# A change to a kernel

A Trainium2 kernel in raw Bass. Each change is traced through the code before it is run; then its result is given, and at the end why.

## The inputs

The reference program's inputs, by name, type and shape:

~~~text
x: float32 [8, 64, 512]
ctx_768: float32 [8, 1601, 384]
L0_xattn_Wq: float32 [512, 512]
L0_xattn_bq: float32 [512]
L0_xattn_Wk: float32 [384, 512]
L0_xattn_bk: float32 [512]
L0_xattn_Wv: float32 [384, 512]
L0_xattn_bv: float32 [512]
L0_xattn_Wo: float32 [512, 512]
L0_xattn_bo: float32 [512]
L0_attn_Wq: float32 [512, 512]
L0_attn_Wkv: float32 [512, 128]
L0_attn_Wk: float32 [128, 512]
L0_attn_Wv: float32 [128, 0]
L0_attn_Wo: float32 [512, 512]
L0_attn_q_g: float32 [32]
L0_attn_k_g: float32 [32]
L0_ffn_router_w: float32 [512, 8]
L0_ffn_router_b: float32 [8]
L0_ffn_w1: float32 [8, 512, 2048]
L0_ffn_b1: float32 [8, 2048]
L0_ffn_w2: float32 [8, 2048, 512]
L0_ffn_b2: float32 [8, 512]
~~~

## The kernel

This version passes the check below. Parts that the changes do not touch are left out, as marked.

~~~python
from contextlib import ExitStack
import concourse.bass as bass
from concourse import mybir
ALU = mybir.AluOpType
ACT = mybir.ActivationFunctionType
AX = mybir.AxisListType
F32 = mybir.dt.float32
F32R = mybir.dt.float32r
U32 = mybir.dt.uint32
I32 = mybir.dt.int32
P = 128
BANK = 512
LN_EPS = 1e-5
def kernel_body(nc, x, ctx_t, wq, bq_t, wk, bk_t, wv, bv_t, wo, bo, router_w, router_b,
                                w1, b1_t, w2, b2, out):
    B, NQ, D = x.shape
    DC, NK = ctx_t.shape[1:]
    T = B * NQ
    TT = T // P
    KD = D // P
    KC = DC // P
    HEADS, HD = 16, D // 16
# ... lines 23 to 26 left out
    E, _, HID = w1.shape
# ... lines 28 to 30 left out
    CHUNKS = len(CHUNK_TILES)
# ... lines 32 to 34 left out
    KEYS_EVEN = [n + n % 2 for n in KEYS]
# ... lines 36 to 38 left out
    HALF = P // 2
# ... lines 40 to 45 left out
    BATCH_UNITS = 2 * HALF_UNITS
    PROJ_BANKS = 3
    assert HALF_UNITS % PROJ_BANKS == 0
# ... lines 49 to 57 stand in the diff
    xn_dram = nc.dram_tensor("xn_scratch", (T, D), F32, kind="Internal").ap()
    out_flat = out.rearrange("b q d -> (b q) d")
    x_rows = x.rearrange("b q d -> (b q) d").rearrange("(t p) d -> p t d", p=P)
    out_rows = out.rearrange("b q d -> (b q) d").rearrange("(t p) d -> p t d", p=P)
    ctx_view = ctx_t.rearrange("b (c p) n -> b p c n", p=P)
    with ExitStack() as stack:
        def sb(name, shape, dt, where=stack):
            return where.enter_context(nc.sbuf_tensor(name, shape, dt))
        def sem(name):
            return stack.enter_context(nc.semaphore(name))
        ps = stack.enter_context(nc.psum_tensor("ps", [P, 8, BANK], F32))
        SCORE_BANK, PROJ_BANK, PV_BANK = 0, 4, 7
        ident = sb("ident", [P, P], F32)
# ... lines 71 to 98 left out
        def place(name, shape, dt, where):
            n = 4
            for m in shape[1:]:
                n *= m
            used[0] += n
            return sb(name, shape, dt, where)
# ... lines 105 to 125 left out
        first, used[0] = ExitStack(), 0
# ... lines 127 to 135 left out
        q_out = place("q_out", [P, KD, T], F32, first)
        first.close()
        moe, used[0] = ExitStack(), 0
# ... lines 139 to 147 stand in the diff
        ot_lo = place("ot_lo", [P, KD, T], F32R, stage2)
        stage2.close()
        used[0] = at
        w_hi.append(place("w_hi1", [P, 2, 4, BANK], F32R, moe))
        w_lo.append(place("w_lo1", [P, 2, 4, BANK], F32R, moe))
        xn = place("xn", [P, TT, D], F32, moe)
        xt_hi = place("xt_hi", [P, KD, T], F32R, moe)
# ... lines 155 to 163 stand in the diff
        bo_bc = place("bo_bc", [P, D], F32, moe)
        stage2, at = ExitStack(), used[0]
        wo_raw = place("wo_raw", [P, KD, D], F32, stage2)
# ... lines 167 to 170 left out
        y_gated = place("y_gated", [P, BT, D], F32, moe)
# ... lines 172 to 175 left out
        b1_sb = place("b1_sb", [P, E, HT], F32, moe)
        rb_bc = place("rb_bc", [P, E], F32, moe)
        assert used[0] <= LOW + 4 * (6 * KC * KEYS_PAD + 4 * KC * D)
        b2_sb = place("b2_sb", [E, D], F32, moe)
        before = place("before", [P, P], F32, moe)
# ... lines 181 to 187 stand in the diff
        idx_next = sb("idx_next", [P, BT], U32, moe)
# ... lines 189 to 194 stand in the diff
        top = sb("top", [P, TT, 8], F32, moe)
        top_at = sb("top_at", [P, TT, 8], U32, moe)
        top_atf = sb("top_atf", [P, TT, 8], F32, moe)
        expert_no = sb("expert_no", [P, E], F32, moe)
# ... lines 199 to 206 left out
        gates_t = sb("gates_t", [E, T], F32, moe)
        block_no = sb("block_no", [P, TABLE], F32, moe)
        count_sb = sb("count_sb", [P, E], F32, moe)
        rank_e = sb("rank_e", [P, E, TT], F32, moe)
        some = sb("some", [P, E], F32, moe)
        PAD = E // 2
        sums = [sb(f"sums{i}", [P, PAD + E], F32, moe) for i in range(4)]
        past = sb("past", [P, TABLE, E], F32, moe)
        past_n = sb("past_n", [P, TABLE, E], F32, moe)
        owner = sb("owner", [P, TABLE], F32, moe)
        start = sb("start", [P, TABLE], F32, moe)
        start2 = sb("start2", [P, TABLE], F32, moe)
# ... lines 219 to 229 stand in the diff
        q_loaded, wo_loaded = sem("q_loaded"), sem("wo_loaded")
        x1_loaded, bo_loaded, small_loaded = sem("x1_loaded"), sem("bo_loaded"), sem("small_loaded")
        w1_loaded = [sem(f"w1_loaded{i}") for i in range(2)]
        w2_loaded = [sem(f"w2_loaded{i}") for i in range(2)]
        q_stored = sem("q_stored")
        zeroed, ident_ready, psum_zeroed = sem("zeroed"), sem("ident_ready"), sem("psum_zeroed")
        tables_ready = sem("tables_ready")
        wq_high, wq_split, wkv_high, wkv_split = sem("wq_high"), sem("wq_split"), sem("wkv_high"), sem("wkv_split")
        q_ready, q_done = sem("q_ready"), sem("q_done")
        var_ready, sd_ready, xn_ready = sem("var_ready"), sem("sd_ready"), sem("xn_ready")
        xt_ready, xt_high, xt_split = sem("xt_ready"), sem("xt_high"), sem("xt_split")
# ... lines 241 to 246 left out
        pv_free, spread_ready = sem("pv_free"), sem("spread_ready")
        pt_ready, pt_high, pt_split = sem("pt_ready"), sem("pt_high"), sem("pt_split")
        pv_ready, pv_taken = sem("pv_ready"), sem("pv_taken")
        wo_high, wo_split, ot_high, ot_split = sem("wo_high"), sem("wo_split"), sem("ot_high"), sem("ot_split")
        x1_product = sem("x1_product")
        rw_high, rw_split, numbers_ready = sem("rw_high"), sem("rw_split"), sem("numbers_ready")
        logits_product, negtop_ready, eg_ready = sem("logits_product"), sem("negtop_ready"), sem("eg_ready")
        logits_t_ready, logits_turned, counts_taken = sem("logits_t_ready"), sem("logits_turned"), sem("counts_taken")
        gates_ready, gates_turned, gates_t_ready = sem("gates_ready"), sem("gates_turned"), sem("gates_t_ready")
        b2_product = sem("b2_product")
# ... lines 257 to 268 stand in the diff
        KEY_UNITS = [0, 1]
        def unit_no(b, s, k):
# ... lines 271 to 277 left out
        PIECES = 2
        PIECE = 4 // PIECES
# ... lines 280 to 283 left out
        def units_of(s):
            half, c = (1 - s // CHUNKS) if s >= 0 else 0, s % CHUNKS
# ... lines 286 to 289 left out
        def first_queries(quad, copy):
            to = (quad + 2 * copy) % HPG
            return (slice(HD * quad, HD * (quad + 1)), slice(HD * to, HD * (to + 1)), slice(quad // 2, STEPS, 2),
# ... lines 293 to 312 stand in the diff
            return slice(PIECE * piece, PIECE * (piece + 1))
        def three_pass(pe, acc_ap, a_hi, a_lo, b_hi, b_lo, start, stop):
            pe.matmul(acc_ap, a_hi, b_hi, start=start, stop=False)
            pe.matmul(acc_ap, a_hi, b_lo, start=False, stop=False)
            return pe.matmul(acc_ap, a_lo, b_hi, start=False, stop=stop)
# ... lines 318 to 404 left out
        def _(pool):
# ... lines 406 to 438 left out
            def place_queries(b, g):
                for half in range(2):
                    for quad in range(HPG):
                        rows, cols = slice(HD * quad, HD * (quad + 1)), slice(NQ * (quad % 2), NQ * (quad % 2 + 1))
# ... lines 443 to 481 left out
            nc.gpsimd.tensor_tensor(rw_lo[:], rw_raw[:], rw_hi[:].bitcast(F32), ALU.subtract).then_inc(rw_split, 1)
# ... lines 483 to 486 left out
            nc.gpsimd.affine_select(out=before[:], in_=ones[:], compare_op=ALU.is_gt, fill=0.0, base=0,
                                    pattern=[[1, P]], channel_multiplier=-1).then_inc(numbers_ready, 1)
            nc.gpsimd.iota(token_no[:], pattern=[[P, TT]], base=0, channel_multiplier=1,
# ... lines 490 to 499 stand in the diff
                pool.wait_ge(idx_ready, b + 1)
# ... lines 501 to 508 stand in the diff
                pool.wait_ge(gate_set, b + 1)
                pool.wait_ge(rows_moved, moved)
                for u in range(BT):
                    pool.wait_ge(y_taken[u], y_taken_by(b + 1))
                    if u == 0:
# ... lines 514 to 524 stand in the diff
            moved, all_moved = pool.alloc_register("moved"), pool.alloc_register("all_moved")
            pool.reg_mov(moved, 32)
# ... lines 527 to 531 left out
            for i in range(2):
                pool.wait_ge(w1_loaded[i], 16 * (HG // 2 * blocks + 1))
                pool.wait_ge(w2_loaded[i], 16 * (HG // 2 * blocks + 1))
            pool.wait_ge(rows_moved, all_moved)
        @block.scalar
        def _(act):
# ... lines 538 to 549 left out
            def proj_high_part(unit, n, bank):
                kind, a, c = unit
                act.wait_ge(proj_ready, n + 1)
                if kind == "keys":
                    m = KEYS_EVEN[c]
                    for i in range(2):
                        rows = slice(i * HALF, (i + 1) * HALF)
# ... lines 557 to 563 left out
            def job_high(b, s, ks):
                for k in ks:
                    n = UNIT0[s % CHUNKS] + k
                    bank = PROJ_BANK + (n % PROJ_BANKS)
# ... lines 568 to 573 left out
            for c in range(CHUNKS):
                job_high(None, c, range(UNITS[c]))
                if c == 0:
# ... lines 577 to 579 left out
                    for copy in range(2):
                        for quad in range(HPG):
                            src, to, pairs, cols = first_queries(quad, copy)
# ... lines 583 to 588 left out
            def step(b, s, before, last=False):
                act.wait_ge(negmax_ready, STEPS * b + s + 1)
                w = KEY0[FULL]
                nc.scalar.activation(probs[:, 0:w].rearrange("p (c k) -> p c k", c=FULL),
                                     ps[:, SCORE_BANK:SCORE_BANK + FULL, 0:KEYS[0]], ACT.Exp,
                                     bias=negmax[:, 0:1], accum_out=rowsum[:, 0:1]).then_inc(exp_done, 1)
                nc.scalar.activation(probs[:, w:NK], ps[:, SCORE_BANK + FULL, 0:KEYS[FULL]], ACT.Exp,
                                     bias=negmax[:, 0:1], accum_out=rowsum[:, 1:2]).then_inc(exp_done, 1)
                has_job = not (last and s >= CHUNKS)
                if has_job:
                    job_high(b, s, range(EARLY))
                for c in range(CHUNKS):
                    act.wait_ge(pt_ready, CHUNKS * (STEPS * b + s) + c + 1)
                    n = CHUNK_TILES[c]
                    nc.scalar.copy(pt_mix[:, TILE0[c]:TILE0[c] + n, 0, :],
                                   ps[:, SCORE_BANK + c, 0:n * P].rearrange("p (t r) -> p t r", t=n)
                                   ).then_inc(pt_high, 1)
                if has_job:
                    job_high(b, s, range(EARLY, UNITS[s % CHUNKS]))
                if last and s == CHUNKS:
                    act.wait_ge(pv_free, frees(B - 1, 0))
                    context_high(slice(0, TILES_BEFORE * P))
                if last and s == CHUNKS + 1:
                    act.wait_ge(wo_loaded, 16)
                    nc.scalar.copy(wo_hi[:], wo_raw[:]).then_inc(wo_high, 1)
# ... lines 614 to 623 left out
            def w1_high_piece(group, piece, b=0):
                slot = group % 2
                if piece == 0:
                    act.wait_ge(w1_loaded[slot], 16 * (HG // 2 * b + group // 2 + 1))
                nc.scalar.copy(w_hi[slot][:, 0, piece_of(piece), :], w_raw[slot][:, 0, piece_of(piece), :]
                               ).then_inc(w1_high, 1)
            def w2_high_piece(group, piece, b=0):
                slot = group % 2
                if piece == 0:
                    act.wait_ge(w2_loaded[slot], 16 * (HG // 2 * b + group // 2 + 1))
                nc.scalar.copy(w_hi[slot][:, 1, piece_of(piece), :], w_raw[slot][:, 1, piece_of(piece), :]
                               ).then_inc(w2_high, 1)
# ... lines 636 to 643 left out
            for k in range(KD):
                act.wait_ge(xt_ready, KD + k + 1)
                nc.scalar.copy(xt_hi[:, k, :], ps[:, 4 + k, :]).then_inc(xt_high, 1)
# ... lines 647 to 650 left out
            for piece in range(PIECES):
                w1_high_piece(1, piece)
            act.wait_ge(table_ready, 1)
            blocks = act.value_load(table[0:1, TABLE:TABLE + 1], min_val=1, max_val=MAX_BLOCKS)
# ... lines 655 to 709 stand in the diff
            def step(ins):
                steps[0] += 1
                ins.then_inc(vector_step, 1)
                dve.wait_ge(vector_step, steps[0])
            def layernorm(src, dst, n):
# ... lines 715 to 717 left out
                nc.vector.tensor_scalar(ve[:], mv[:, :, 1], LN_EPS, None, ALU.add).then_inc(var_ready, 1)
# ... lines 719 to 750 left out
            def proj_low_part(unit, n, bank):
                kind, a, c = unit
                dve.wait_ge(proj_high, n + 1)
                if kind == "keys":
                    m = KEYS_EVEN[c]
                    cols = slice(KEY0[c], KEY0[c] + m)
                    for i in range(2):
                        rows, other = slice(i * HALF, (i + 1) * HALF), slice((1 - i) * HALF, (2 - i) * HALF)
# ... lines 759 to 880 left out
            def w1_low_piece(group, piece, b=0):
                slot = group % 2
                dve.wait_ge(w1_high, pieces_done(b, group, piece))
                nc.vector.tensor_tensor(w_lo[slot][:, 0, piece_of(piece), :], w_raw[slot][:, 0, piece_of(piece), :],
                                        w_hi[slot][:, 0, piece_of(piece), :].bitcast(F32),
                                        ALU.subtract).then_inc(w1_split, 1)
            def w2_low_piece(group, piece, b=0):
                slot = group % 2
                dve.wait_ge(w2_high, pieces_done(b, group, piece))
                nc.vector.tensor_tensor(w_lo[slot][:, 1, piece_of(piece), :], w_raw[slot][:, 1, piece_of(piece), :],
                                        w_hi[slot][:, 1, piece_of(piece), :].bitcast(F32),
                                        ALU.subtract).then_inc(w2_split, 1)
# ... lines 893 to 923 left out
            nc.vector.scalar_tensor_tensor(out=others[:], in0=keep[:], scalar=1.0,
                                           in1=from_end[:].rearrange("p (t o) -> p t o", o=1).broadcast_to([P, TT, E]),
                                           op0=ALU.subtract, op1=ALU.mult).then_inc(vector_step, 1)
# ... lines 927 to 933 left out
            for t in range(TT):
                last = nc.vector.tensor_scalar(gates[:, t, :], egk[:, t, :], ginv[:, t:t + 1], None, ALU.mult)
# ... lines 936 to 959 stand in the diff
                    dve.wait_ge(y_taken[u], y_taken_by(b))
                dve.wait_ge(rows_moved, 64 * b + 32)
                nc.vector.tensor_copy(idx_cur[:], idx_next[:])
                nc.vector.tensor_copy(gate_cur[:], gate_next[:]).then_inc(gate_set, 1)
# ... lines 964 to 982 stand in the diff
            take_rows(0)
# ... lines 984 to 991 stand in the diff
                                             ALU.add))
            blocks_to = sums[3][:, PAD:].rearrange("p (o e) -> p o e", o=1).broadcast_to([P, TABLE, E])
            blocks_of = sums[0][:, PAD:].rearrange("p (o e) -> p o e", o=1).broadcast_to([P, TABLE, E])
# ... lines 995 to 998 left out
            nc.vector.tensor_scalar(table_f[:, 0:TABLE], owner[:], float(E - 1), None, ALU.min)
            step(nc.vector.tensor_copy(table_f[:, TABLE:TABLE + 1], sums[3][:, PAD + E - 1:PAD + E]))
            nc.vector.tensor_copy(table[:], table_f[:]).then_inc(table_ready, 1)
# ... lines 1002 to 1085 stand in the diff
                pe.wait_ge(xn_ready, n)
                for k in range(KD):
                    for t in range(TT):
# ... lines 1089 to 1100 left out
            def project(unit, n, bank):
                kind, a, c = unit
                for k in range(KC):
                    if kind == "keys":
                        slot, m, cols = c % 2, KEYS_EVEN[c], slice(a * P, (a + 1) * P)
                        last = three_pass(pe, ps[:, bank, 0:m], wk_hi[:, k, cols], wk_lo[:, k, cols],
                                          ctx_hi[slot][:, k, 0:m], ctx_lo[slot][:, k, 0:m], k == 0, k == KC - 1)
                    else:
# ... lines 1109 to 1111 left out
                        cols = slice(c * w, (c + 1) * w)
# ... lines 1113 to 1222 left out
            for t in range(TT):
                last = pe.transpose(ps[0:E, 3, t * P:(t + 1) * P], gates[:, t, :], ident[:])
            last.then_inc(gates_turned, 1)
            def find_rows(b):
# ... lines 1227 to 1325 stand in the diff
    import numpy as _np
    import concourse.bacc as _bacc
# ... lines 1328 to 1354 left out
~~~

## The check

Each version is built for the chip and then run in the instruction-level simulator with its race detector on. The run must end, and the outputs must be finite and agree with the reference within bounds. A version can fail by a data race, a semaphore race, a deadlock, NaN or inf, wrong values, a read of memory that it has not written, or a refusal by the build. The simulator fills memory that was never written with NaN and refuses most reads of bytes that still belong to an earlier tile.

## Change 1, to the kernel above

~~~diff
--- before.py
+++ after.py
@@ -49,9 +49,12 @@
     HG = HID // (4 * P)
     HT = HID // P
     TOP_K = 2
-    BLOCK = 2 * P
-    BT = BLOCK // P
-    assert T <= 2 * BLOCK
+    REST = P // 4
+    BLOCK = P + REST
+    ROWS = (P, REST)
+    BT = len(ROWS)
+    MOST = -(-T // BLOCK)
+    assert TT == D // P
     MAX_BLOCKS = (TOP_K * T + (E - 1) * (BLOCK - 1)) // BLOCK + 1
     TABLE = MAX_BLOCKS + 1
     q_dram = nc.dram_tensor("q_scratch", (D, T), F32, kind="Internal").ap()
@@ -139,9 +142,9 @@
         w_raw = [None, place("w_raw1", [P, 2, 4, BANK], F32, moe)]
         w_hi = [place("w_hi0", [P, 2, 4, BANK], F32R, moe)]
         w_lo = [place("w_lo0", [P, 2, 4, BANK], F32R, moe)]
-        h_f32 = place("h_f32", [P, 2 * BLOCK], F32, moe)
-        h_hi = place("h_hi", [P, 2 * BLOCK], F32R, moe)
-        h_lo = place("h_lo", [P, 2 * BLOCK], F32R, moe)
+        h_part = place("h_part", [P, 2, BLOCK], F32, moe)
+        h_sum = place("h_sum", [P, 4, BLOCK], F32, moe)
+        h_mix = place("h_mix", [P, 4, 2, BLOCK], F32R, moe)
         stage2, at = ExitStack(), used[0]
         assert used[0] >= 4 * 2 * KT * D and used[0] + 4 * 2 * KD * T <= 4 * (2 * KT * D + STEPS // 2 * NKE)
         ot_hi = place("ot_hi", [P, KD, T], F32R, stage2)
@@ -155,9 +158,8 @@
         xt_lo = place("xt_lo", [P, KD, T], F32R, moe)
         sel = place("sel", [P, TT, BLOCK], F32R, moe)
         xg_raw = place("xg_raw", [P, BT, D], F32, moe)
-        xg_hi = place("xg_hi", [P, KD, BLOCK], F32R, moe)
-        xg_lo = place("xg_lo", [P, KD, BLOCK], F32R, moe)
-        h_pre = place("h_pre", [P, BANK], F32, moe)
+        xg_mix = place("xg_mix", [P, KD, 2, BLOCK], F32R, moe)
+        yt = place("yt", [P, KD, BLOCK], F32, moe)
         pad_to(LOW, "moe_pad", moe)
         acc = place("acc", [P, TT, D], F32, moe)
         w_raw[0] = place("w_raw0", [P, 2, 4, BANK], F32, moe)
@@ -181,7 +183,7 @@
         slot_no = place("slot_no", [P, BLOCK], F32, moe)
         b1_cur = sb("b1_cur", [P, 1, HT], F32, moe)
         token_no = sb("token_no", [P, TT], F32, moe)
-        who_e = sb("who_e", [P, E, TT, 4], F32R, moe)
+        gates_e = sb("gates_e", [P, E, TT, 2], F32R, moe)
         who = sb("who", [P, 1, TT, 4], F32R, moe)
         from_end = sb("from_end", [P, TT], F32, moe)
         others = sb("others", [P, TT, E], F32, moe)
@@ -189,6 +191,8 @@
         idx_cur = sb("idx_cur", [P, BT], U32, moe)
         gate_next = sb("gate_next", [P, BT], F32, moe)
         gate_cur = sb("gate_cur", [P, BT], F32, moe)
+        key_raw = sb("key_raw", [P, 1, TT], F32, moe)
+        key_wrap = sb("key_wrap", [P, 1, TT], F32, moe)
         key_cur = sb("key_cur", [P, 1, TT], F32, moe)
         logits_t = sb("logits_t", [E, T], F32, moe)
         logits = sb("logits", [P, TT, E], F32, moe)
@@ -219,11 +223,6 @@
         base = sb("base", [P, TABLE], F32, moe)
         table_f = sb("table_f", [P, TABLE + 1], F32, moe)
         table = sb("table", [P, TABLE + 1], I32, moe)
-        owned = sb("owned", [P, TABLE, E], F32, moe)
-        owned_n = sb("owned_n", [P, TABLE, E], F32, moe)
-        left = sb("left", [P, TABLE], F32, moe)
-        left2 = sb("left2", [P, TABLE], F32, moe)
-        wide = sb("wide", [P, TABLE], I32, moe)
         moe.close()
         x_loaded, wq_loaded, bias_loaded, wkv_loaded = sem("x_loaded"), sem("wq_loaded"), sem("bias_loaded"), sem("wkv_loaded")
         ctx_loaded = [sem(f"ctx_loaded{i}") for i in range(2)]
@@ -257,12 +256,13 @@
         counts_product, table_ready, keep_ready = sem("counts_product"), sem("table_ready"), sem("keep_ready")
         xn_stored, sums_stored, rows_moved = sem("xn_stored"), sem("sums_stored"), sem("rows_moved")
         idx_product, idx_ready, xg_turned = sem("idx_product"), sem("idx_ready"), sem("xg_turned")
-        wide_ready = sem("wide_ready")
+        rows_cleared = sem("rows_cleared")
         w1_high, w1_split, w2_high, w2_split = sem("w1_high"), sem("w1_split"), sem("w2_high"), sem("w2_split")
-        h_relu, b1_set, gate_set, key_set, sel_ready = sem("h_relu"), sem("b1_set"), sem("gate_set"), sem("key_set"), sem("sel_ready")
+        b1_set, gate_set, key_set, sel_ready = sem("b1_set"), sem("gate_set"), sem("key_set"), sem("sel_ready")
         xg_high, xg_low = sem("xg_high"), sem("xg_low")
-        h_ready, h_high, h_split = sem("h_ready"), sem("h_high"), sem("h_split")
-        y_ready = sem("y_ready")
+        h_ready, h_parted, h_summed = sem("h_ready"), sem("h_parted"), sem("h_summed")
+        h_high, h_split = sem("h_high"), sem("h_split")
+        y_product, y_summed, y_turned = sem("y_product"), sem("y_summed"), sem("y_turned")
         y_taken = [sem(f"y_taken{i}") for i in range(BT)]
         def job_no(b, s):
             return CHUNKS + STEPS * b + s
@@ -293,20 +293,16 @@
                     slice(NQ * (quad % 2), NQ * (quad % 2 + 1)))
         def x1_bank(t):
             return PROJ_BANK + t if t < TILES_BEFORE else t - TILES_BEFORE
-        def h_cols(c):
-            return slice(c % 2 * BLOCK, (c % 2 + 1) * BLOCK)
+        def hidden_bank(c):
+            return 6 + c % 2
+        HIDDEN_AHEAD = 2
+        FOUND = slice(480, 480 + 4 * BT)
         def rows_of(t):
             return P if t < KT - 1 else KLAST
-        def turned_bank(i):
-            return 3 if i < 2 else 6
-        def hidden_bank(g):
-            return 2 if g % 2 == 0 else 1
-        def b2_bank(t):
-            return (0, 1, 6, 7)[t]
         def rows_moved_by(b):
             return 64 * b + 64
         def y_taken_by(b):
-            return TT // BT + b
+            return 1 + b
         def pieces_done(b, group, piece):
             return PIECES * (HG * b + group) + piece + 1
         def piece_of(piece):
@@ -490,10 +486,11 @@
                            allow_small_or_imprecise_dtypes=True).then_inc(numbers_ready, 1)
             nc.gpsimd.iota(from_end[:], pattern=[[P, TT]], base=1 - T, channel_multiplier=1,
                            allow_small_or_imprecise_dtypes=True).then_inc(numbers_ready, 1)
+            nc.gpsimd.memset(gate_next[:], 0.0).then_inc(rows_cleared, 1)
+            nc.gpsimd.memset(idx_next[:].bitcast(F32), 0.0).then_inc(rows_cleared, 1)
             pool.wait_ge(numbers_ready, 6)
             for i in (0, 3):
-                last = nc.gpsimd.tensor_copy(who_e[:, :, :, i],
-                                             token_no[:].rearrange("p (o t) -> p o t", o=1).broadcast_to([P, E, TT]))
+                last = nc.gpsimd.tensor_copy(who[:, 0, :, i], token_no[:])
             last.then_inc(numbers_ready, 1)
             def gather_rows(b, moved=None):
                 pool.wait_ge(xn_stored, 16)
@@ -501,8 +498,8 @@
                 if moved is not None:
                     pool.reg_add(moved, moved, 32)
                 for u in range(BT):
-                    nc.gpsimd.indirect_dma_start(xg_raw[:, u, :], None, xn_dram,
-                                                 bass.IndirectOffsetOnAxis(idx_next[:, u:u + 1], 0),
+                    nc.gpsimd.indirect_dma_start(xg_raw[0:ROWS[u], u, :], None, xn_dram,
+                                                 bass.IndirectOffsetOnAxis(idx_next[0:ROWS[u], u:u + 1], 0),
                                                  bounds_check=T - 1).then_inc(rows_moved, 16)
             def add_rows(b, moved, all_moved):
                 pool.wait_ge(sums_stored, 16)
@@ -514,11 +511,10 @@
                         pool.reg_add(all_moved, all_moved, 64)
                     else:
                         pool.reg_add(moved, moved, 32)
-                    nc.gpsimd.indirect_dma_start(out_flat, bass.IndirectOffsetOnAxis(idx_cur[:, u:u + 1], 0),
-                                                 y_gated[:, u, :], None, bounds_check=T - 1, compute_op=ALU.add).then_inc(rows_moved, 16)
+                    nc.gpsimd.indirect_dma_start(out_flat, bass.IndirectOffsetOnAxis(idx_cur[0:ROWS[u], u:u + 1], 0),
+                                                 y_gated[0:ROWS[u], u, :], None, bounds_check=T - 1, compute_op=ALU.add).then_inc(rows_moved, 16)
             gather_rows(0)
-            for u in range(BT):
-                pool.wait_ge(y_taken[u], TT // BT)
+            pool.wait_ge(y_summed, TT)
             nc.gpsimd.dma_start(out_rows, acc[:]).then_inc(sums_stored, 16)
             pool.wait_ge(table_ready, 1)
             blocks = pool.value_load(table[0:1, TABLE:TABLE + 1], min_val=1, max_val=MAX_BLOCKS)
@@ -655,55 +651,50 @@
             def gathered_high(b):
                 for half in range(2):
                     act.wait_ge(xg_turned, 2 * b + half + 1)
-                    nc.scalar.copy(xg_hi[:, 2 * half:2 * half + 2, :],
-                                   ps[:, 4 + half, :].rearrange("p (k s) -> p k s", k=2)).then_inc(xg_high, 1)
+                    nc.scalar.copy(xg_mix[:, 2 * half:2 * half + 2, 0, :],
+                                   ps[:, 4 + half, 0:2 * BLOCK].rearrange("p (k s) -> p k s", k=2)).then_inc(xg_high, 1)
+            def low_term(b, c):
+                act.wait_ge(h_ready, HT * b + c + 1)
+                nc.scalar.activation(h_part[:, c % 2, :], ps[:, hidden_bank(c), BLOCK:2 * BLOCK], ACT.Identity,
+                                     bias=b1_cur[:, 0, c:c + 1]).then_inc(h_parted, 1)
+            def relu_high(b, c):
+                act.wait_ge(h_summed, HIDDEN_AHEAD + HT * b + c + 1)
+                nc.scalar.activation(h_mix[:, c % 4, 0, :], h_sum[:, c % 4, :], ACT.Relu).then_inc(h_high, 1)
+            def weight_high(b, c):
+                g, i = c // 4, c % 4
+                if i < 2:
+                    w1_high_piece(g + 1, i, b)
+                else:
+                    w2_high_piece(g + 1, i - 2, b)
             def gate_rows(b):
-                act.wait_ge(y_ready, BT * b + 1)
                 act.wait_ge(gate_set, b + 1)
                 act.wait_ge(rows_moved, rows_moved_by(b))
-                nc.scalar.activation(y_gated[:, 0, :], ps[:, 0, :], ACT.Identity, scale=gate_cur[:, 0:1]).then_inc(y_taken[0], 1)
+                for u in range(BT):
+                    act.wait_ge(y_turned, BT * b + u + 1)
+                    nc.scalar.activation(y_gated[0:ROWS[u], u, :], ps[0:ROWS[u], 4 + u, :], ACT.Identity,
+                                         scale=gate_cur[0:ROWS[u], u:u + 1]).then_inc(y_taken[u], 1)
             gathered_high(0)
-            act.wait_ge(wide_ready, 1)
+            act.wait_ge(b1_set, 1)
+            for c in range(HIDDEN_AHEAD):
+                low_term(0, c)
+                relu_high(0, c)
             with act.Fori(0, blocks) as b:
-                act.wait_ge(b1_set, b + 1)
-                is_wide = act.value_load(wide[0:1, bass.ds(b, 1)], min_val=0, max_val=1)
-                with act.If(is_wide > 0):
-                    for c in range(HT):
-                        act.wait_ge(h_ready, HT * b + c + 1)
-                        for h in (h_f32, h_hi):
-                            last = nc.scalar.activation(h[:, h_cols(c)], ps[:, 2 + c % 2, 0:BLOCK], ACT.Relu,
-                                                        bias=b1_cur[:, 0, c:c + 1])
-                        last.then_inc(h_high, 1)
-                        g = c // 4
-                        if c % 4 == 0 and g > 0:
-                            w1_high_piece(g + 1, 1, b)
-                        elif c % 4 == 1:
-                            w2_high_piece(g + 1, 0, b)
-                        elif c % 4 == 2:
-                            w2_high_piece(g + 1, 1, b)
-                        elif c % 4 == 3:
-                            w1_high_piece(g + 2, 0, b)
-                    w1_high_piece(HG + 1, 1, b)
-                    gathered_high(b + 1)
-                    gate_rows(b)
-                with act.Else():
-                    for g in range(HG):
-                        done = HT * b + 4 * g
-                        act.wait_ge(h_ready, done + 2)
-                        nc.scalar.copy(h_pre[:], ps[:, hidden_bank(g), :]).then_inc(h_high, 2)
-                        for piece in range(PIECES):
-                            w1_high_piece(g + 2, piece, b)
-                        act.wait_ge(h_ready, done + 4)
-                        for h in (h_f32, h_hi):
-                            for i in range(2):
-                                cols = slice(i * P, (i + 1) * P)
-                                last = nc.scalar.activation(h[:, cols], ps[:, turned_bank(i), cols], ACT.Relu,
-                                                            bias=b1_cur[:, 0, 4 * g + i:4 * g + i + 1])
-                        last.then_inc(h_high, 2)
-                        for piece in range(PIECES):
-                            w2_high_piece(g + 1, piece, b)
-                    gathered_high(b + 1)
-                    gate_rows(b)
+                for c in range(HIDDEN_AHEAD, HT):
+                    low_term(b, c)
+                    if c == HT - 1:
+                        relu_high(b, c)
+                        gathered_high(b + 1)
+                    weight_high(b, c)
+                    if c < HT - 1:
+                        relu_high(b, c)
+                act.wait_ge(b1_set, b + 2)
+                low_term(b + 1, 0)
+                weight_high(b + 1, 0)
+                relu_high(b + 1, 0)
+                gate_rows(b)
+                low_term(b + 1, 1)
+                weight_high(b + 1, 1)
+                relu_high(b + 1, 1)
         @block.vector
         def _(dve):
             steps = [0]
@@ -936,24 +927,33 @@
             last.then_inc(gates_ready, 1)
             dve.wait_ge(gates_ready, 1)
             by_expert = gates[:].rearrange("p t e -> p e t")
-            step(nc.vector.tensor_copy(who_e[:, :, :, 1], by_expert))
-            nc.vector.tensor_tensor(who_e[:, :, :, 2], by_expert, who_e[:, :, :, 1].bitcast(F32), ALU.subtract)
+            step(nc.vector.tensor_copy(gates_e[:, :, :, 0], by_expert))
+            nc.vector.tensor_tensor(gates_e[:, :, :, 1], by_expert, gates_e[:, :, :, 0].bitcast(F32), ALU.subtract)
             dve.wait_ge(numbers_ready, 7)
             dve.wait_ge(counts_product, 1)
             step(nc.vector.tensor_tensor(rank_e[:], ps[:, 2, 0:TT * E].rearrange("p (t e) -> p e t", t=TT),
                                          others[:].rearrange("p t e -> p e t"), ALU.add))
-            def select(b, ranks, first_rank, who_of):
-                nc.vector.tensor_copy(who[:], who_of)
-                nc.vector.tensor_scalar(key_cur[:], ranks, first_rank, None, ALU.subtract).then_inc(key_set, 1)
-                dve.wait_ge(key_set, b + 1)
+            def select(b, ranks, first_rank, gates_of):
+                nc.vector.scalar_tensor_tensor(out=who[:, 0, :, 1:3],
+                                               in0=ranks.rearrange("p o (t i) -> p (o t) i", i=1).broadcast_to([P, TT, 2]),
+                                               scalar=first_rank, in1=gates_of.bitcast(F32), op0=ALU.is_ge, op1=ALU.mult)
+                nc.vector.tensor_scalar(key_raw[:], ranks, first_rank, None, ALU.subtract).then_inc(key_set, 1)
+                dve.wait_ge(key_set, 3 * b + 1)
+                nc.vector.tensor_scalar(key_wrap[:], key_raw[:], 0.0, float(T), ALU.is_lt, ALU.mult).then_inc(key_set, 1)
+                dve.wait_ge(key_set, 3 * b + 2)
+                nc.vector.tensor_tensor(key_cur[:], key_raw[:], key_wrap[:], ALU.add).then_inc(key_set, 1)
+                dve.wait_ge(key_set, 3 * b + 3)
                 for t in range(TT):
                     last = nc.vector.tensor_scalar(sel[:, t, :], slot_no[:], key_cur[:, 0, t:t + 1], None, ALU.is_equal)
                 last.then_inc(sel_ready, 1)
             def take_rows(b):
                 dve.wait_ge(idx_product, b + 1)
-                found = ps[:, 7, 0:4 * BT].rearrange("p (u i) -> p u i", i=4)
-                nc.vector.tensor_copy(idx_next[:], found[:, :, 0])
-                nc.vector.tensor_reduce(gate_next[:], found[:, :, 1:3], AX.X, ALU.add).then_inc(idx_ready, 1)
+                for u in range(BT):
+                    n = ROWS[u]
+                    found = ps[0:n, 5, FOUND].rearrange("p (u i) -> p u i", i=4)[:, u:u + 1, :]
+                    nc.vector.tensor_copy(idx_next[0:n, u:u + 1], found[:, :, 0])
+                    last = nc.vector.tensor_reduce(gate_next[0:n, u:u + 1], found[:, :, 1:3], AX.X, ALU.add)
+                last.then_inc(idx_ready, 1)
             def rows_in_use(b):
                 dve.wait_ge(idx_ready, b + 1)
                 for u in range(BT):
@@ -964,19 +964,37 @@
             def gathered_low(b):
                 for half in range(2):
                     dve.wait_ge(xg_high, 2 * b + half + 1)
-                    nc.vector.tensor_tensor(xg_lo[:, 2 * half:2 * half + 2, :],
-                                            ps[:, 4 + half, :].rearrange("p (k s) -> p k s", k=2),
-                                            xg_hi[:, 2 * half:2 * half + 2, :].bitcast(F32), ALU.subtract
+                    nc.vector.tensor_tensor(xg_mix[:, 2 * half:2 * half + 2, 1, :],
+                                            ps[:, 4 + half, 0:2 * BLOCK].rearrange("p (k s) -> p k s", k=2),
+                                            xg_mix[:, 2 * half:2 * half + 2, 0, :].bitcast(F32), ALU.subtract
                                             ).then_inc(xg_low, 1)
-            def gate_rows(b):
-                dve.wait_ge(y_ready, BT * b + 2)
-                dve.wait_ge(gate_set, b + 1)
-                dve.wait_ge(rows_moved, rows_moved_by(b))
-                nc.vector.tensor_scalar(y_gated[:, 1, :], ps[:, 1, :], gate_cur[:, 1:2], None, ALU.mult).then_inc(y_taken[1], 1)
-            def no_rows(b):
-                dve.wait_ge(rows_moved, rows_moved_by(b))
-                nc.vector.memset(y_gated[:, 1, :], 0.0).then_inc(y_taken[1], 1)
-            select(0, rank_e[:, 0:1, :], 0.0, who_e[:, 0:1, :, :])
+            def take_bias(expert):
+                nc.vector.tensor_copy(b1_cur[:], b1_sb[:, expert, :]).then_inc(b1_set, 1)
+            def sum_hidden(b, c):
+                dve.wait_ge(h_parted, HT * b + c + 1)
+                nc.vector.tensor_tensor(h_sum[:, c % 4, :], ps[:, hidden_bank(c), 0:BLOCK], h_part[:, c % 2, :],
+                                        ALU.add).then_inc(h_summed, 1)
+            def relu_low(b, c):
+                dve.wait_ge(h_high, HT * b + c + 1)
+                nc.vector.scalar_tensor_tensor(out=h_mix[:, c % 4, 1, :], in0=h_sum[:, c % 4, :], scalar=0.0,
+                                               in1=h_mix[:, c % 4, 0, :].bitcast(F32), op0=ALU.max,
+                                               op1=ALU.subtract).then_inc(h_split, 1)
+            def weight_low(b, c):
+                g, i = c // 4, c % 4
+                if i < 2:
+                    w1_low_piece(g + 1, i, b)
+                else:
+                    w2_low_piece(g + 1, i - 2, b)
+            def sum_outputs(b):
+                for m in range(KD):
+                    dve.wait_ge(y_product, KD * b + m + 1)
+                    nc.vector.tensor_reduce(yt[:, m, :], ps[:, m, 0:2 * BLOCK].rearrange("p (i s) -> p s i", i=2),
+                                            AX.X, ALU.add).then_inc(y_summed, 1)
+            dve.wait_ge(rows_cleared, 2)
+            dve.sem_inc(h_summed, HIDDEN_AHEAD)
+            for u in range(BT):
+                dve.sem_inc(y_taken[u], 1)
+            select(0, rank_e[:, 0:1, :], 0.0, gates_e[:, 0, :, :])
             dve.wait_ge(gates_turned, 1)
             nc.vector.tensor_copy(gates_t[:], ps[0:E, 3, :]).then_inc(gates_t_ready, 1)
             step(nc.vector.tensor_copy(count_sb[:], ps[:, 2, TT * E:(TT + 1) * E]))
@@ -984,8 +1002,9 @@
             count = count_sb[:]
             step(nc.vector.tensor_scalar(some[:], count, 0.0, None, ALU.is_gt))
             step(nc.vector.memset(some[:, 0:1], 1.0))
-            step(nc.vector.scalar_tensor_tensor(out=sums[0][:, PAD:], in0=count, scalar=float(BLOCK), in1=some[:],
-                                                op0=ALU.is_gt, op1=ALU.add))
+            for i in range(1, MOST):
+                step(nc.vector.scalar_tensor_tensor(out=sums[0][:, PAD:], in0=count, scalar=float(i * BLOCK),
+                                                    in1=some[:] if i == 1 else sums[0][:, PAD:], op0=ALU.is_gt, op1=ALU.add))
             for i in range(3):
                 d = 1 << i
                 step(nc.vector.tensor_tensor(sums[i + 1][:, PAD:], sums[i][:, PAD:], sums[i][:, PAD - d:PAD - d + E],
@@ -1002,84 +1021,44 @@
             step(nc.vector.tensor_reduce(start[:], past_n[:], AX.X, ALU.add))
             step(nc.vector.tensor_tensor(start2[:], block_no[:], start[:], ALU.subtract))
             step(nc.vector.tensor_scalar(base[:], start2[:], float(BLOCK), None, ALU.mult))
-            step(nc.vector.tensor_tensor(owned[:], owner[:].rearrange("p (b o) -> p b o", o=1).broadcast_to([P, TABLE, E]),
-                                         expert_no[:].rearrange("p (o e) -> p o e", o=1).broadcast_to([P, TABLE, E]),
-                                         ALU.is_equal))
-            step(nc.vector.tensor_tensor(owned_n[:], owned[:],
-                                         count.rearrange("p (o e) -> p o e", o=1).broadcast_to([P, TABLE, E]), ALU.mult))
-            step(nc.vector.tensor_reduce(left[:], owned_n[:], AX.X, ALU.add))
-            step(nc.vector.tensor_tensor(left2[:], left[:], base[:], ALU.subtract))
-            nc.vector.tensor_scalar(wide[:], left2[:], float(P), None, ALU.is_gt).then_inc(wide_ready, 1)
             gathered_low(0)
-            for piece in range(PIECES):
-                w2_low_piece(0, piece)
+            take_bias(slice(0, 1))
+            sum_hidden(0, 0)
+            w2_low_piece(0, 0)
+            relu_low(0, 0)
             for t in range(TT):
                 dve.wait_ge(b2_product, t + 1)
-                nc.vector.tensor_tensor(acc[:, t, :], ps[:, b2_bank(t), :], acc[:, t, :], ALU.add).then_inc(y_taken[t % BT], 1)
+                nc.vector.tensor_tensor(acc[:, t, :], ps[:, t, :], acc[:, t, :], ALU.add).then_inc(y_summed, 1)
+            sum_hidden(0, 1)
+            w2_low_piece(0, 1)
+            relu_low(0, 1)
             dve.wait_ge(table_ready, 1)
-            dve.wait_ge(wide_ready, 1)
             blocks = dve.value_load(table[0:1, TABLE:TABLE + 1], min_val=1, max_val=MAX_BLOCKS)
             for piece in range(PIECES):
                 w1_low_piece(1, piece)
-            def select_next(b):
+            with dve.Fori(0, blocks) as b:
                 expert_next = dve.value_load(table[0:1, bass.ds(b + 1, 1)], min_val=0, max_val=E - 1)
-                select(b + 1, rank_e[:, bass.ds(expert_next, 1), :], base[:, bass.ds(b + 1, 1)],
-                       who_e[:, bass.ds(expert_next, 1), :, :])
-            with dve.Fori(0, blocks) as b:
-                expert = dve.value_load(table[0:1, bass.ds(b, 1)], min_val=0, max_val=E - 1)
-                nc.vector.tensor_copy(b1_cur[:], b1_sb[:, bass.ds(expert, 1), :]).then_inc(b1_set, 1)
-                is_wide = dve.value_load(wide[0:1, bass.ds(b, 1)], min_val=0, max_val=1)
-                with dve.If(is_wide > 0):
-                    for c in range(HT):
-                        cols = h_cols(c)
-                        dve.wait_ge(h_high, HT * b + c + 1)
-                        nc.vector.tensor_tensor(h_lo[:, cols], h_f32[:, cols], h_hi[:, cols].bitcast(F32),
-                                                ALU.subtract).then_inc(h_split, 1)
-                        g = (c - 1) // 4
-                        if c % 4 == 1 and g > 0:
-                            w1_low_piece(g + 1, 1, b)
-                        elif c % 4 == 2:
-                            w2_low_piece(g + 1, 0, b)
-                        elif c % 4 == 3:
-                            w2_low_piece(g + 1, 1, b)
-                        elif c % 4 == 0 and c > 0:
-                            w1_low_piece(g + 2, 0, b)
-                        if c == 4:
-                            rows_in_use(b)
-                            select_next(b)
-                        if c == HT // 2:
-                            take_rows(b + 1)
-                    w1_low_piece(HG + 1, 0, b)
-                    w1_low_piece(HG + 1, 1, b)
-                    dve.sem_inc(h_relu, HG)
-                    gathered_low(b + 1)
-                    gate_rows(b)
-                with dve.Else():
-                    for g in range(HG):
-                        if g > 0:
-                            for piece in range(PIECES):
-                                w2_low_piece(g, piece, b)
-                        if g == 1:
-                            rows_in_use(b)
-                            select_next(b)
-                        dve.wait_ge(h_ready, HT * b + 4 * g + 4)
-                        for h in (h_f32, h_hi):
-                            for i in range(2, 4):
-                                cols = slice(i * P, (i + 1) * P)
-                                last = nc.vector.tensor_scalar(h[:, cols], ps[:, turned_bank(i), cols],
-                                                               b1_cur[:, 0, 4 * g + i:4 * g + i + 1], 0.0, ALU.add, ALU.max)
-                        last.then_inc(h_relu, 1)
-                        dve.wait_ge(h_high, HT * b + 4 * g + 4)
-                        dve.wait_ge(h_relu, HG * b + g + 1)
-                        nc.vector.tensor_tensor(h_lo[:], h_f32[:], h_hi[:].bitcast(F32), ALU.subtract).then_inc(h_split, 4)
-                        if g == 1:
-                            take_rows(b + 1)
-                        for piece in range(PIECES):
-                            w1_low_piece(g + 2, piece, b)
-                    for piece in range(PIECES):
-                        w2_low_piece(HG, piece, b)
-                    no_rows(b)
-                    gathered_low(b + 1)
+                for c in range(HIDDEN_AHEAD, HT):
+                    sum_hidden(b, c)
+                    if c == HT - 1:
+                        relu_low(b, c)
+                        gathered_low(b + 1)
+                    weight_low(b, c)
+                    if c < HT - 1:
+                        relu_low(b, c)
+                    if c == 3:
+                        select(b + 1, rank_e[:, bass.ds(expert_next, 1), :], base[:, bass.ds(b + 1, 1)],
+                               gates_e[:, bass.ds(expert_next, 1), :, :].rearrange("p o t i -> p (o t) i"))
+                    if c == 7:
+                        rows_in_use(b)
+                        dve.wait_ge(gate_set, b + 1)
+                        take_rows(b + 1)
+                take_bias(bass.ds(expert_next, 1))
+                sum_outputs(b)
+                for c in range(HIDDEN_AHEAD):
+                    sum_hidden(b + 1, c)
+                    weight_low(b + 1, c)
+                    relu_low(b + 1, c)
         @block.tensor
         def _(pe):
             def turn(src, bank0, n):
@@ -1227,99 +1206,79 @@
                 pe.wait_ge(sel_ready, b + 1)
                 for u in range(BT):
                     for t in range(TT):
-                        last = pe.matmul(ps[:, 7, 4 * u:4 * u + 4], sel[:, t, u * P:(u + 1) * P], who[:, 0, t, :],
-                                         start=(t == 0), stop=(t == TT - 1))
+                        last = pe.matmul(ps[0:ROWS[u], 5, FOUND.start + 4 * u:FOUND.start + 4 * u + 4],
+                                         sel[:, t, u * P:u * P + ROWS[u]], who[:, 0, t, :], start=(t == 0), stop=(t == TT - 1))
                 last.then_inc(idx_product, 1)
             def turn_rows(b, moved):
                 pe.wait_ge(rows_moved, moved)
                 for half in range(2):
                     for k in range(2):
                         for u in range(BT):
-                            d = slice((2 * half + k) * P, (2 * half + k + 1) * P)
-                            last = pe.transpose(ps[:, 4 + half, k * BLOCK + u * P:k * BLOCK + (u + 1) * P],
-                                                xg_raw[:, u, d], ident[:])
+                            n, d = ROWS[u], slice((2 * half + k) * P, (2 * half + k + 1) * P)
+                            last = pe.transpose(ps[:, 4 + half, k * BLOCK + u * P:k * BLOCK + u * P + n],
+                                                xg_raw[0:n, u, d], ident[0:n, 0:n])
                     last.then_inc(xg_turned, 1)
+            def doubled(bank, hi, lo, mix, first, end):
+                both, high = ps[:, bank, 0:2 * BLOCK], ps[:, bank, 0:BLOCK]
+                pe.matmul(both.rearrange("p (i s) -> p i s", i=2), hi, mix, start=first, stop=False)
+                return pe.matmul(high, lo, mix[:, 0, :], start=False, stop=end)
             def hidden(b, c):
                 g, i = c // 4, c % 4
-                if c >= 2:
-                    pe.wait_ge(h_split, HT * b + c - 1)
+                pe.wait_ge(h_summed, HT * b + c + 1)
                 cols = slice(i * P, (i + 1) * P)
                 for k in range(KD):
                     if i == 0:
                         pe.wait_ge(w1_split, pieces_done(b, g, k // PIECE))
                     if c == 0:
                         pe.wait_ge(xg_low, 2 * b + k // 2 + 1)
-                    last = three_pass(pe, ps[:, 2 + c % 2, 0:BLOCK], w_hi[g % 2][:, 0, k, cols], w_lo[g % 2][:, 0, k, cols],
-                                      xg_hi[:, k, :], xg_lo[:, k, :], k == 0, k == KD - 1)
+                    last = doubled(hidden_bank(c), w_hi[g % 2][:, 0, k, cols], w_lo[g % 2][:, 0, k, cols], xg_mix[:, k, :, :],
+                                   k == 0, k == KD - 1)
                 last.then_inc(h_ready, 1)
-            def outputs(b, c, tiles):
+            def outputs(b, c):
                 g, i = c // 4, c % 4
                 pe.wait_ge(w2_split, pieces_done(b, g, i // PIECE))
                 pe.wait_ge(h_split, HT * b + c + 1)
-                for t in range(tiles):
+                for m in range(KD):
                     if c == 0:
-                        pe.wait_ge(y_taken[t], y_taken_by(b))
-                    first = c % 2 * BLOCK + t * P if tiles == BT else i * P
-                    rows = slice(first, first + P)
-                    last = three_pass(pe, ps[:, t, :], h_hi[:, rows], h_lo[:, rows],
-                                      w_hi[g % 2][:, 1, i, :], w_lo[g % 2][:, 1, i, :], c == 0, c == HT - 1)
+                        pe.wait_ge(y_summed, KD * b + m + 1)
+                    cols = slice(m * P, (m + 1) * P)
+                    last = doubled(m, w_hi[g % 2][:, 1, i, cols], w_lo[g % 2][:, 1, i, cols], h_mix[:, c % 4, :, :],
+                                   c == 0, c == HT - 1)
                     if c == HT - 1:
-                        last.then_inc(y_ready, 1 if t < tiles - 1 else BT - t)
+                        last.then_inc(y_product, 1)
+            def turn_outputs(b):
+                for u in range(BT):
+                    for m in range(KD):
+                        if u == 0:
+                            pe.wait_ge(y_summed, KD * (b + 1) + m + 1)
+                        last = pe.transpose(ps[0:ROWS[u], 4 + u, m * P:(m + 1) * P], yt[:, m, u * P:u * P + ROWS[u]], ident[:])
+                    last.then_inc(y_turned, 1)
             find_rows(0)
             pe.wait_ge(gates_t_ready, 1)
             for t in range(TT):
                 if t == 2:
                     turn_rows(0, 32)
                     pe.wait_ge(idx_ready, 1)
-                pe.matmul(ps[:, b2_bank(t), :], gates_t[:, t * P:(t + 1) * P], b2_sb[:], start=True,
+                pe.matmul(ps[:, t, :], gates_t[:, t * P:(t + 1) * P], b2_sb[:], start=True,
                           stop=True).then_inc(b2_product, 1)
+            for c in range(HIDDEN_AHEAD):
+                hidden(0, c)
             pe.wait_ge(table_ready, 1)
             blocks = pe.value_load(table[0:1, TABLE:TABLE + 1], min_val=1, max_val=MAX_BLOCKS)
-            pe.wait_ge(wide_ready, 1)
-            def wide_block(b):
-                hidden(b, 0)
-                for c in range(1, HT):
-                    hidden(b, c)
-                    if c == HT // 2:
+            with pe.Fori(0, blocks) as b:
+                for c in range(HT):
+                    if c + HIDDEN_AHEAD < HT:
+                        hidden(b, c + HIDDEN_AHEAD)
+                    if c == 4:
+                        pe.wait_ge(y_taken[1], y_taken_by(b))
                         find_rows(b + 1)
-                    outputs(b, c - 1, BT)
-                turn_rows(b + 1, rows_moved_by(b))
-                outputs(b, HT - 1, BT)
-            def hidden_group(b, g):
-                if g == 1:
-                    pe.wait_ge(y_taken[1], y_taken_by(b))
-                for k in range(KD):
-                    pe.wait_ge(w1_split, pieces_done(b, g, k // PIECE))
-                    if g == 0:
-                        pe.wait_ge(xg_low, 2 * b + k // 2 + 1)
-                    last = three_pass(pe, ps[:, hidden_bank(g), :], xg_hi[:, k, 0:P], xg_lo[:, k, 0:P], w_hi[g % 2][:, 0, k, :],
-                                      w_lo[g % 2][:, 0, k, :], k == 0, k == KD - 1)
-                last.then_inc(h_ready, 2)
-            def turn_hidden(b, g):
-                pe.wait_ge(h_high, HT * b + 4 * g + 2)
-                for i in range(4):
-                    cols = slice(i * P, (i + 1) * P)
-                    last = pe.transpose(ps[:, turned_bank(i), cols], h_pre[:, cols], ident[:])
-                last.then_inc(h_ready, 2)
-            def narrow_block(b):
-                hidden_group(b, 0)
-                turn_hidden(b, 0)
-                for g in range(1, HG):
-                    hidden_group(b, g)
-                    if g == 2:
-                        find_rows(b + 1)
-                    for i in range(4):
-                        outputs(b, 4 * (g - 1) + i, 1)
-                    turn_hidden(b, g)
-                turn_rows(b + 1, rows_moved_by(b))
-                for i in range(4):
-                    outputs(b, 4 * (HG - 1) + i, 1)
-            with pe.Fori(0, blocks) as b:
-                is_wide = pe.value_load(wide[0:1, bass.ds(b, 1)], min_val=0, max_val=1)
-                with pe.If(is_wide > 0):
-                    wide_block(b)
-                with pe.Else():
-                    narrow_block(b)
+                    if c == HT - 3:
+                        pe.wait_ge(y_taken[0], y_taken_by(b))
+                        turn_rows(b + 1, rows_moved_by(b))
+                    outputs(b, c)
+                hidden(b + 1, 0)
+                turn_outputs(b)
+                hidden(b + 1, 1)
 _INS = ["x", "ctx_t", "wq", "bq_t", "wk", "bk_t", "wv", "bv_t", "wo", "bo", "router_w", "router_b",
         "w1", "b1_t", "w2", "b2"]
 def kernel(**inputs):
~~~

### Trace

1. The diff, in order.
- Constants: BLOCK 256 to 160, ROWS=(128,32), BT=2, MOST. With D=T=512, TT=KD=4; `w1.shape` gives E=8. HT=4·HG, taken as 16.
- SBUF: `h_part`, `h_sum`, `h_mix`, `xg_mix` and `yt` replace `h_f32/h_hi/h_lo`, `xg_hi/xg_lo` and `h_pre`. `gates_e` replaces `who_e`; `key_raw` and `key_wrap` are new; the `wide` set goes.
- Semaphores: `rows_cleared`, `h_parted`, `h_summed`, `y_product`, `y_summed`, `y_turned` come; `h_relu`, `wide_ready`, `y_ready` go.
- PSUM: hidden in banks 6/7, outputs in 0-3, gathered rows in 4/5, found indices in bank 5 columns 480:488, turned outputs in 4/5.
- Pool: two memsets, direct copies into `who`, partial gathers and adds, a `y_summed` wait.
- Scalar, Vector, Tensor: one loop body without If, pipelined two hidden tiles ahead.

2. Space. The h tiles go from 6144 B to 1280+2560+5120=8960 B (+2816). `sel` is -1536, the xg pair 8192 to 5120 (-3072), `h_pre` to `yt` +512. Net before `pad_to(LOW)` is -1280. The stage2 assert sees used[0]=49152+8960=58112. Its lower side is easier. Its upper side needs 58112+16384=74496 <= 4096·KT + 2·STEPS·NKE, where 71680 fitted before. KT, STEPS and NKE are left out, so this cannot be totalled; it stays a small open risk.

3. Selection. The expression `(keep-1)*from_end` adds T-1-token to an unkept token. If the unprinted product counts kept tokens before it, ranks are a permutation of 0..511. Key = rank-base, plus 512 if negative. Does base 480 leave empty slots? Slots 0..31 take ranks 480..511 and slots 32..159 take ranks 0..127, all distinct. Their gates are zeroed by `op0=ALU.is_ge` against `first_rank`. Rows in one scatter stay unique, as the Trainium skill's DMA page demands for accumulate-add. The block count is 1 + [count>160] + [count>320] + [count>480], which covers 512. MAX_BLOCKS=2137//160+1=14 and TABLE=15, so b+1 is in range.

4. Same-engine hazards in `select`. `key_raw` is waited at 3b+1, `key_wrap` at 3b+2, `key_cur` at 3b+3. Three increments per call match. `who` columns 0 and 3 are written by Pool before `numbers_ready` 7, which Vector waits for. Rewriting columns 1:3 for b+1 follows `take_rows(b)`, which waited `idx_product`, so PE has finished reading. The sources in `gates_e` precede the `rank_e` step.

5. Unwritten bytes: rows 32..127 of column 1 in `idx_next` and `gate_next` are never produced by `take_rows`, yet `rows_in_use` copies whole tiles. Both are memset by Pool and `dve.wait_ge(rows_cleared, 2)` precedes. Gathers, gating and scatter use only `0:ROWS[u]`.

6. The `doubled` arithmetic: the first matmul fills 320 columns with hi·x_hi and hi·x_lo; the second adds lo·x_hi to 0:160. Could the second overwrite? `start=first` set bits on all 320 columns, and the second has start=False, so it adds. Columns 160:320 are never written by a matmul with stop=True; on hardware, the Trainium skill's PSUM page says, `last_mm` has no observable effect and a synchronised read mid-group is permitted. No other group shares banks 0-3 or 6/7 while open. 320 fits a bank.

7. Hidden pipeline. `h_summed` starts at 2. hidden(0,0) waits 1, hidden(0,1) waits 2, hidden(0,2) waits 3 = sum_hidden(0,0), which frees bank 6. Middle: hidden(b,9) waits 16b+10, which is sum(b,7), bank 7. Last: hidden(b+1,0) waits 16b+17, sum(b,14). Scalar reads columns 160:320, then Vector reads 0:160 after `h_parted`, so the two never share the bank at once.

8. Ring reuse. `h_part` (2 slots): low_term(c) follows relu_high(c-1), which waited sum(c-1), so slot c-2 is read. `h_sum` (4 slots): relu_low(c-4) waited for Scalar's read. `h_mix` (4 slots): writing c follows h_ready(c), and hidden(c) is issued after outputs(c-3); matmuls complete in program order, so outputs(c-4) is done.

9. Weights. Does w2 of group g+1 overwrite what outputs(4g-1) still reads? It is written at c=4g+2 after h_ready(4g+2), and hidden(4g+2) stands behind outputs(4g-1). That closes exactly. w1 of g+1 at c=4g follows hidden(4g), after all of group g-1. The sequence is c=2,3 w2 g1; 4,5 w1 g2; 12,13 w1 g4; 14,15 w2 g4; then (b+1,0),(b+1,1) give w1 g1. For block 0 the preamble supplies w1 g1. Piece counts match.

10. Banks 4/5. find_rows(0) writes bank 5; turn_rows(0,32) writes it later, behind a gather that needs `idx_ready` 1, so the found values were read. In the loop, find_rows(b+1) waits `y_taken[1]` >= b+1, so gating of b-1 has left bank 5; xg reads of b ended before hidden(b,0). turn_rows waits `y_taken[0]`. turn_outputs(b) overwrites both banks after hidden(b+1,0), which waited `xg_low` 2(b+1)+2. Closed.

11. Start of the phase: b2 now uses banks 2 and 3. Bank 2 holds counts; `count_sb` is read before take_rows(0), whose `idx_ready` PE awaits before t=2. Bank 3 holds turned gates, read before `gates_t_ready`. Banks 6/7 held xt parts; the logits matmuls that consume xt_split are left out, but the old code also reused those banks here.

12. `y_summed`: four acc increments, then four per block. outputs(b,0) waits 4b+m+1 and turn_outputs(b) waits 4(b+1)+m+1. Pool's wait of 4 precedes the acc store. `yt` is rewritten only after `y_product` of b, which PE issues after turn_outputs(b-1).

13. Rows: gather(0) gives 32; gather(1) 64; add(0) 96. `rows_in_use(b)` waits 64b+32, `rows_moved_by(b)` 64b+64. add(b) cannot be issued before gate_rows(b), nor gather(b+1) before take_rows(b+1), so no wait is met by another DMA's counts. Rewriting `idx_next` follows the new `gate_set` wait. The preset y_taken=1 precedes every Scalar increment, since gate_rows(0) needs `gate_set`.

14. Cycle check at the loop end. PE: outputs(15), hidden(b+1,0), turn_outputs(b), hidden(b+1,1). Scalar: gathered_high, weight 15, low_term(b+1,0) after `b1_set` b+2, relu, gate_rows(b), low_term(b+1,1). Vector: gathered_low, weight 15, take_bias, sum_outputs, sum_hidden(b+1,0), then (b+1,1). Each wait points to earlier work. take_bias follows `h_parted` of c=15, so `b1_cur` is no longer read. At c=7 take_rows needs find_rows at PE's c=4, which needs the select at c=3. No cycle. After the last trip the extra hidden tiles use valid clamped table entries and unique indices.

15. Weighing: no fault is found. The riskiest new access is the w2 rewrite at c=4g+2, closed by `act.wait_ge(h_ready, HT * b + c + 1)` with PE order. What remains are the stage2 size assert and early Pool writes to `who`, `idx_next` and `gate_next`, whose addresses against earlier tiles are not printed. A pass is the forecast.

Verdict before the run: it passes the check (chance of passing: 80 in 100).

### Result

The version passed the check. It also gave the right result on a Trainium2 chip.

## Why change 1 passed

A near version failed with a data race:

~~~text
PsumBankConflict: PSUM bank conflict (core 0): PE WRITE(ps) and the earlier DVE READ(ps) both use PSUM bank 0, partitions 0-31, and nothing orders them: the earlier instruction is DVE instruction #1658 and engine PE is only synchronized with DVE instructions through #1657.
Prior Instruction I-2772 : DVE TensorTensor wait:S[b2_product]>=1 out=[dt.float32@acc_set:[[2048, 128], [1, 512]]] in=[dt.float32@ps_set:[[4096, 128], [1, 512]], dt.float32@acc_set:[[2048, 128], [1, 512]]] op=AluOpType.add  update:S[acc_ready]++1
[cut]
~~~

From that version to this one (the hunks that bear on the fault; 4 others are left out):

~~~diff
--- before.py
+++ after.py
@@ -55,4 +55,5 @@
     BT = len(ROWS)
     MOST = -(-T // BLOCK)
+    assert TT == D // P
     MAX_BLOCKS = (TOP_K * T + (E - 1) * (BLOCK - 1)) // BLOCK + 1
     TABLE = MAX_BLOCKS + 1
@@ -256,5 +257,5 @@
         xn_stored, sums_stored, rows_moved = sem("xn_stored"), sem("sums_stored"), sem("rows_moved")
         idx_product, idx_ready, xg_turned = sem("idx_product"), sem("idx_ready"), sem("xg_turned")
-        rows_cleared, acc_ready = sem("rows_cleared"), sem("acc_ready")
+        rows_cleared = sem("rows_cleared")
         w1_high, w1_split, w2_high, w2_split = sem("w1_high"), sem("w1_split"), sem("w2_high"), sem("w2_split")
         b1_set, gate_set, key_set, sel_ready = sem("b1_set"), sem("gate_set"), sem("key_set"), sem("sel_ready")
@@ -514,5 +515,5 @@
                                                  y_gated[0:ROWS[u], u, :], None, bounds_check=T - 1, compute_op=ALU.add).then_inc(rows_moved, 16)
             gather_rows(0)
-            pool.wait_ge(acc_ready, TT)
+            pool.wait_ge(y_summed, TT)
             nc.gpsimd.dma_start(out_rows, acc[:]).then_inc(sums_stored, 16)
             pool.wait_ge(table_ready, 1)
@@ -1028,6 +1029,5 @@
             for t in range(TT):
                 dve.wait_ge(b2_product, t + 1)
-                nc.vector.tensor_tensor(acc[:, t, :], ps[:, t, :], acc[:, t, :], ALU.add).then_inc(acc_ready, 1)
-            dve.sem_inc(y_summed, KD)
+                nc.vector.tensor_tensor(acc[:, t, :], ps[:, t, :], acc[:, t, :], ALU.add).then_inc(y_summed, 1)
             sum_hidden(0, 1)
             w2_low_piece(0, 1)
~~~

The easiest place to break is the handover of banks 0-3 from the b2 products to the first block's outputs. `outputs(0, 0)` writes bank m after `pe.wait_ge(y_summed, KD * b + m + 1)`. In this version each add that reads `ps[:, t, :]` carries `.then_inc(y_summed, 1)`, so values 1 to 4 mean that banks 0 to 3 have been read. `assert TT == D // P` keeps the four adds equal to the KD increments which the later counts assume, and Pool's `pool.wait_ge(y_summed, TT)` rests on the same adds.

The near version put `acc_ready` on the adds and released PE by a separate `dve.sem_inc(y_summed, KD)`. Its message names a PE write and the earlier DVE read of bank 0, the add that waits `b2_product>=1` and updates `acc_ready`, with PE synchronized only through #1657. PE waits on nothing that the add itself increments. The Trainium skill's PSUM page gives the rule: a trailing sequencer-only increment is by itself no completion signal, so it belongs on the engine instruction or on a drain, and two engines on one bank and quadrant must be ordered. The remaining presets, of `h_summed` and `y_taken`, guard no read of their own: `xg_low` already orders the bank 5 reads, and the earlier use of banks 6/7 lies in left-out lines.

The trace in hindsight. The forecast was right. Step 12 comes nearest: "four acc increments, then four per block". It counts `y_summed` correctly, but never says that the increment sits on the add which reads the bank, which is what the near version lacked; the closing step ranks the w2 rewrite highest instead. Step 3 is false in "The block count is 1 + [count>160]": the first term is `some`, [count>0], forced to 1 only for expert 0, so another empty expert gets 0 blocks. Steps 2, 3 and 11 rest partly on left-out lines (KT, STEPS, NKE; the rank product; the earlier use of banks 6/7). The pass settles the stage2 assert and, in the simulator, the addresses of the early Pool writes.

To carry over. When a change hands a PSUM bank to another engine under a new semaphore, check that each increment is attached to the instruction that last reads that bank or to a later compute instruction of its engine, not to a separate `sem_inc` with neither a wait for that read nor a drain before it, and that these increments add up to the count the waits assume.
